# A change to a kernel

A Trainium2 kernel in raw Bass. Each change is traced through the code before it is run; then its result is given, and at the end why.

## The inputs

From the reference program:

~~~python
kernel_name = 'mk_conv_seq_d2_conv_nhwc512_r4_3c9ce2'
~~~

The reference program's inputs, by name, type and shape:

~~~text
x: float32 [4, 32, 32, 128]
L0_conv_attn_mask: float32 [16, 64, 64]
L0_conv_norm1_g: float32 [128]
L0_conv_norm1_b: float32 [128]
L0_conv_qkv_w: float32 [384, 128]
L0_conv_qkv_b: float32 [384]
L0_conv_proj_w: float32 [128, 128]
L0_conv_proj_b: float32 [128]
L0_conv_norm2_g: float32 [128]
L0_conv_norm2_b: float32 [128]
L0_conv_fc1_w: float32 [1024, 128]
L0_conv_fc1_b: float32 [1024]
L0_conv_fc2_w: float32 [128, 512]
L0_conv_fc2_b: float32 [128]
L1_conv_Wq: float32 [128, 16]
L1_conv_bq: float32 [16]
L1_conv_Wk: float32 [128, 16]
L1_conv_bk: float32 [16]
L1_conv_Wv: float32 [128, 128]
L1_conv_bv: float32 [128]
L1_conv_gamma: float32 [1]
~~~

## The kernel

This version passes the check below. Parts that the changes do not touch are left out, as marked.

~~~python
from contextlib import ExitStack
import concourse.bass as bass
import numpy as np
from concourse import mybir
F32 = mybir.dt.float32
F16 = mybir.dt.float16
BF16 = mybir.dt.bfloat16
ALU = mybir.AluOpType
ACT = mybir.ActivationFunctionType
AX = mybir.AxisListType
B, H, W, DIM = 4, 32, 32, 128
WIN, SHIFT = 8, 4
HEADS, HD = 16, 8
NWIN = (H // WIN) * (W // WIN)
WTOK = WIN * WIN
PAIRS = NWIN * B // 2
TOK = B * H * W
CHUNK = 512
CHUNKS = TOK // CHUNK
TPC = CHUNK // 128
HIDDEN = 4 * DIM
HBLK = HIDDEN // 128
# ... lines 23 to 26 left out
WSCALE = 64.0
MSCALE = 256.0
RSCALE = 1024.0
ROWS = 32
HP = HEADS // 2
MAXROW = 3 * HD
def at(start, size):
    return bass.ds(start, size)
def build(nc, t):
    ctx = ExitStack()
    with ctx:
        def sb(name, shape, dt=F32):
            return ctx.enter_context(nc.sbuf_tensor(name, shape, dt))
        def sem(name):
            return ctx.enter_context(nc.semaphore(name))
        qkv_w = sb("qkv_w", [128, 3 * DIM])
        qkv_b = sb("qkv_b", [33, 3 * DIM])
        g1b1 = sb("g1b1", [128, 4])
        gains = sb("gains", [128, 4])
        w_scaled = sb("w_scaled", [128, 2 * HIDDEN])
        b_sum = sb("b_sum", [33, 3 * DIM])
        qkv_w16 = sb("qkv_w16", [128, 2, 3 * DIM], F16)
        qkv_b16 = sb("qkv_b16", [33, 3 * DIM], F16)
        sel33 = sb("sel33", [33, 128], F16)
        rope = sb("rope", [128, 2, 2, HD])
        ident = sb("ident", [128, 128])
        ident16 = sb("ident16", [128, 128], F16)
        identb = sb("identb", [128, 128], BF16)
        proj_w = sb("proj_w", [128, DIM])
        proj_ws = sb("proj_ws", [128, DIM])
        proj_w16 = sb("proj_w16", [128, 2, DIM], F16)
        proj_b = sb("proj_b", [128, DIM])
        fc1_w = sb("fc1_w", [128, 2 * HIDDEN])
        fc1_w16 = sb("fc1_w16", [128, 2, 2 * HIDDEN], F16)
        fc1_b = sb("fc1_b", [128, 2 * HBLK])
        fc1_bias = sb("fc1_bias", [128, 2 * HBLK])
        fc2_w = sb("fc2_w", [128, HBLK, DIM])
        fc2_ws = sb("fc2_ws", [128, HBLK, DIM])
        cols = sb("cols", [128, 4])
        fg_w = sb("fg_w", [128, 2, 64])
        fg_b = sb("fg_b", [64, 4])
        wv = sb("wv", [128, DIM])
        ln_const = sb("ln_const", [128, 3, TPC])
        ones = sb("ones", [128, 128])
        mask_f = sb("mask_f", [128, 2, NWIN, WTOK])
        mask16 = sb("mask16", [128, 3, 2, NWIN, WTOK], BF16)
        mask_max = sb("mask_max", [128, 1])
        mask_any = sb("mask_any", [128, 1])
        x_all = sb("x_all", [128, PAIRS, DIM])
        a_all = sb("a_all", [128, PAIRS, 2, HP, HD])
        until_mlp = ExitStack()
        xn_all = until_mlp.enter_context(nc.sbuf_tensor("xn_all", [128, PAIRS, 2, 128], F16))
        v_hi = until_mlp.enter_context(nc.sbuf_tensor("v_hi", [128, 2, HP, 2, 2, HD + 1], F16))
        v_lo = until_mlp.enter_context(nc.sbuf_tensor("v_lo", [128, 2, HP, 2, 2, HD + 1], F16))
        q_rows = until_mlp.enter_context(nc.sbuf_tensor("q_rows", [128, 2, HEADS, ROWS], F16))
        k_rows = until_mlp.enter_context(nc.sbuf_tensor("k_rows", [128, 2, HEADS, ROWS], F16))
        k_t = until_mlp.enter_context(nc.sbuf_tensor("k_t", [128, 2, 4, 4, 128], F16))
        ps = ctx.enter_context(nc.psum_tensor("ps", [128, 8, 512], F32))
        const_loaded = sem("const_loaded")
        qkv_loaded = sem("qkv_loaded")
        mask_loaded = sem("mask_loaded")
        attn_loaded = sem("attn_loaded")
        rest_loaded = sem("rest_loaded")
        x_loaded = [sem(f"x_loaded{c}") for c in range(CHUNKS)]
        rows_set = sem("rows_set")
        v_set = sem("v_set")
        gains_ready = sem("gains_ready")
        qkv_w_scaled = sem("qkv_w_scaled")
        qkv_w_hi = sem("qkv_w_hi")
        qkv_w_lo = sem("qkv_w_lo")
        qkv_b_sum = sem("qkv_b_sum")
        qkv_b_ready = sem("qkv_b_ready")
        proj_w_scaled = sem("proj_w_scaled")
        proj_w_hi = sem("proj_w_hi")
        proj_w_lo = sem("proj_w_lo")
        mask_hi = sem("mask_hi")
        mask_rest = sem("mask_rest")
        mask_mid = sem("mask_mid")
        mask_lo = sem("mask_lo")
        mask_top = sem("mask_top")
        mask_known = sem("mask_known")
# ... lines 108 to 113 left out
        ln_stats = sem("ln_stats")
        ln_pool = sem("ln_pool")
        ln_rstd = sem("ln_rstd")
        ln_norm = sem("ln_norm")
        ln_hi = sem("ln_hi")
        ln_lo = sem("ln_lo")
        ln_turned = sem("ln_turned")
        ln_ready = sem("ln_ready")
# ... lines 122 to 142 left out
        plo_done = sem("plo_done")
# ... lines 144 to 146 left out
        def wait(eng, s, value):
            if not isinstance(value, int) or value > 0:
                eng.wait_ge(s, value)
# ... lines 150 to 331 stand in the diff
            q_t = tmp("q_t", [128, 2, 4, 128], F16)
            q_t2 = tmp("q_t2", [128, 2, 4, 128], F16)
            mx = tmp("mx", [128, 2, HEADS])
            e_buf = tmp("e_buf", [128, 2, HEADS, WTOK])
            p_hi = tmp("p_hi", [128, 2, HEADS, WTOK], F16)
            p_lo = tmp("p_lo", [128, 2, HEADS, WTOK], F16)
            rec = tmp("rec", [128, 2, HP, 2])
            S_BANK, ST_BANK, QKV_BANK, T1_BANK, T2_BANK, PV_BANK = 0, 2, 4, 5, 6, 7
            qkv_ps = ps[:, QKV_BANK, :]
            v_ps = ps[:, T2_BANK, 256:256 + DIM]
            t1_ps = ps[:, T1_BANK, :].bitcast(F16).rearrange("p (a c q) -> p a c q", a=2, c=4)
            t2_ps = ps[:, T2_BANK, 0:256].bitcast(F16).rearrange("p (c q) -> p c q", c=4)
# ... lines 344 to 352 stand in the diff
                for n in range(LOOP_TO, LAST + 1):
                    body(n, n // 2, n % 2)
            def valid(n, lag):
                return not isinstance(n, int) or 0 <= n - lag < PAIRS
            def turned_keys(copy, u, groups):
                for j in groups:
# ... lines 359 to 368 stand in the diff
                    pe.wait_ge(mask_hi, 1)
                    pe.wait_ge(mask_known, 1)
                    pe.wait_ge(v_set, 4)
                    pe.wait_ge(rows_set, 4)
                    def project(out, i, cols):
                        for n, (xs, ws) in enumerate(((0, 0), (0, 1), (1, 0))):
                            pe.matmul(out, xn_all[:, at(i, 1), xs, :].rearrange("p a q -> p (a q)"),
# ... lines 376 to 390 left out
                    def turn(out, rows):
                        for c in range(4):
                            last = pe.transpose(out[:, c, :], rows[:, 4 * c:4 * c + 4, :].rearrange("p h r -> p (h r)"),
                                                ident16[:])
                        return last
                    def body(n, it, u, parts):
                        v = 1 - u
                        def queries(buf, par):
                            return lambda h, e: buf[:, par, h // 4, 64 * e:64 * e + 64]
                        def keys(par):
# ... lines 401 to 406 stand in the diff
                            wait(pe, ka_ready, n + 1)
                            wait(pe, max_done, n)
                            scores(S_BANK, queries(q_t, u), keys(u), it, 0, parts).then_inc(s_done, 1)
                        if valid(n, 1):
                            wait(pe, q2_ready, n)
                            wait(pe, exp_done, n - 1)
                            scores(ST_BANK, keys(v), queries(q_t2, v), it if u else it - 1, 1, parts).then_inc(st_done, 1)
                        if valid(n, -1):
# ... lines 415 to 418 left out
                            turn(t1_ps[:, 1], k_rows[:, v]).then_inc(t1_done, 1)
                        if isinstance(n, int) and n == PAIRS + 1:
                            pe.wait_ge(rest_loaded, 16 * len(REST))
                            for k in range(2 * HBLK):
                                last = pe.matmul(qkv_ps[:, k:k + 1], fc1_w[:, 128 * k:128 * k + 128], g1b1[:, 3:4],
                                                 start=True, stop=True)
                            last.then_inc(fc1_b_sum, 1)
# ... lines 426 to 431 stand in the diff
                                    last = pe.matmul(out, p[:, v, 2 * hp:2 * hp + 2, :].rearrange("p h q -> p (h q)"),
                                                     w[:, v, hp].rearrange("p e r d -> p (e r d)"),
                                                     start=(k == 0 and hp == 0), stop=(k == 2), skip_group_check=True)
                            last.then_inc(pv_done, 1)
                        if valid(n, 1):
                            wait(pe, vlo_done, n - 1)
                            wait(pe, q2_ready, n)
                            project(v_ps, n - 1, slice(2 * DIM, 3 * DIM)).then_inc(v_done, 1)
                        if valid(n, 0):
                            wait(pe, mlo_done, n + 1)
                            wait(pe, q2_ready, n)
                            turn(t2_ps, q_rows[:, u]).then_inc(t2_done, 1)
# ... lines 444 to 454 stand in the diff
                        if valid(n, -2):
                            dve.wait_ge(qk_done, n + 3)
                            wait(dve, r_done, n + 1)
                            x = qkv_ps[:, 0:2 * DIM].rearrange("p (a h d) -> p a h d", a=2, h=HEADS)
                            for dst, k in ((ta, 0), (tb, 1)):
                                last = dve.tensor_tensor(dst[:, u], x,
                                                         rope[:, k].unsqueeze(2).broadcast_to([128, 2, HEADS, HD]), ALU.mult)
                            last.then_inc(rope_done, 1)
                        if valid(n, 0):
                            dve.wait_ge(s_done, n + 1)
                            dve.tensor_reduce(mx[:, u, :], ps[:, S_BANK:S_BANK + 2, :].rearrange("p b (h k) -> p (b h) k", h=8),
                                              AX.X, ALU.max).then_inc(max_done, 1)
# ... lines 467 to 469 left out
                            dve.tensor_scalar(hi, mx[:, u, :], -1.0 / MSCALE, None, ALU.mult).then_inc(mhi_done, 1)
                            dve.wait_ge(mhi_done, n + 1)
                            dve.scalar_tensor_tensor(out=lo, in0=mx[:, u, :], scalar=-1.0 / MSCALE, in1=hi,
                                                     op0=ALU.mult, op1=ALU.subtract).then_inc(mlo_done, 1)
                        if valid(n, 2):
                            dve.wait_ge(vhi_done, n - 1)
                            for e in range(2):
                                rows = slice(64 * e, 64 * e + 64)
# ... lines 478 to 485 left out
                        if valid(n, 3):
                            i = n - 3
                            dve.wait_ge(pv_done, n - 2)
                            for r in range(2):
                                rows = slice(64 * r, 64 * r + 64)
# ... lines 491 to 493 left out
                            for r in range(2):
                                rows = slice(64 * r, 64 * r + 64)
                                last = dve.tensor_tensor(
                                    a_all[rows, at(i, 1)].rearrange("p a e h d -> p h (a e) d"),
# ... lines 498 to 510 stand in the diff
                            act.wait_ge(st_done, n)
                            wait(act, plo_done, n - 2)
                            act.activation(e_buf[:, v], ps[:, ST_BANK:ST_BANK + 2, :].rearrange("p b (h q) -> p (b h) q", h=8),
                                           ACT.Exp).then_inc(exp_done, 1)
                        if valid(n, -1):
                            act.wait_ge(qt_ready, n + 2)
                            turned_keys(copy, v, (2, 3)).then_inc(ka_ready, 1)
                        if valid(n, 0):
                            act.wait_ge(t2_done, n + 1)
                            copy(q_t2[:, u], t2_ps).then_inc(q2_ready, 1)
                        if valid(n, 1):
                            act.wait_ge(v_done, n)
                            wait(act, pv_done, n - 2)
                            for e in range(2):
                                rows = slice(64 * e, 64 * e + 64)
# ... lines 526 to 528 left out
                        if valid(n, -2):
                            act.wait_ge(r_done, n + 3)
                            copy(q_rows[:, u, :, 0:16].rearrange("p h (r d) -> p h r d", r=2),
                                 rot[:, u, 0].unsqueeze(2).broadcast_to([128, HEADS, 2, HD]))
                            copy(k_rows[:, u].rearrange("p h (r d) -> p h r d", d=HD)[:, :, 0:3:2, :],
                                 rot[:, u, 1].unsqueeze(2).broadcast_to([128, HEADS, 2, HD])).then_inc(hi_done, 1)
                        if valid(n, 1):
# ... lines 536 to 544 stand in the diff
                        if valid(n, -1):
                            pool.wait_ge(hi_done, n + 2)
                            pool.tensor_tensor(q_rows[:, v, :, 16:24], rot[:, v, 0], q_rows[:, v, :, 0:8], ALU.subtract)
                            pool.memset(q_rows[:, v, :, MAXROW:MAXROW + 2], 0.0)
                            pool.tensor_tensor(k_rows[:, v, :, 8:16], rot[:, v, 1], k_rows[:, v, :, 0:8], ALU.subtract)\
                                .then_inc(lo_done, 1)
                        if valid(n, -2):
                            pool.wait_ge(rope_done, n + 3)
                            wait(pool, hi_done, n + 1)
                            pool.tensor_tensor(
                                rot[:, u].rearrange("p a h (s d) -> p (a h) s d", s=2),
                                ta[:, u].rearrange("p a h (s d) -> p (a h) s d", s=2),
                                tb[:, u].rearrange("p a h (s d) -> p (a h) s d", s=2)[:, :, ::-1, :], ALU.add)\
                                .then_inc(r_done, 1)
# ... lines 559 to 565 stand in the diff
        a_lo = sem("a_lo")
        a_turned = sem("a_turned")
# ... lines 568 to 586 left out
        with ExitStack() as st:
            def tmp(name, shape, dt=F32):
                return st.enter_context(nc.sbuf_tensor(name, shape, dt))
# ... lines 590 to 594 left out
            stats = tmp("stats2", [128, 2, TPC, 6])
            mv = tmp("mv2", [128, 2, TPC, 2])
            veps = tmp("veps2", [128, 2, TPC])
            rstd = tmp("rstd2", [128, 2, TPC])
            nmean = tmp("nmean2", [128, 2, TPC])
            nmr = tmp("nmr2", [128, 2, TPC])
# ... lines 601 to 609 left out
            def steps(eng, body, weights=lambda: None):
                body(-1, 1)
                weights()
                for c in range(0, 2):
                    body(c, c % 2)
                with eng.Fori(1, CHUNKS // 2 - 1) as it:
                    for u in range(2):
                        body(it * 2 + u, u)
                for c in range(CHUNKS - 2, CHUNKS + 2):
                    body(c, c % 2)
            def valid(c, lag):
                return not isinstance(c, int) or 0 <= c - lag < CHUNKS
            with nc.Block() as block:
                @block.gpsimd
                def _(pool):
                    pool.wait_ge(norm_done, PAIRS)
                    def body(c, u):
                        v = 1 - u
                        if valid(c, 0):
                            pool.wait_ge(l2_stats, c * 2 + 2)
                            wait(pool, l2_norm, c - 1)
                            pool.tensor_tensor(veps[:, u, :], mv[:, u, :, 1], ln_const[:, 1, :], ALU.add).then_inc(l2_pool, 1)
                            pool.tensor_tensor(nmean[:, u, :], mv[:, u, :, 0], ln_const[:, 2, :], ALU.mult).then_inc(l2_pool, 1)
                            pool.wait_ge(l2_pool, c * 3 + 2)
                            pool.tensor_tensor(rstd[:, u, :], veps[:, u, :], ln_const[:, 0, :], ALU.pow).then_inc(l2_pool, 1)
                            pool.wait_ge(l2_pool, c * 3 + 3)
                            pool.tensor_tensor(nmr[:, u, :], nmean[:, u, :], rstd[:, u, :], ALU.mult).then_inc(l2_rstd, 1)
                        if valid(c, -1):
                            pool.wait_ge(a_hi, c + 2)
                            wait(pool, a_turned, c)
                            pool.tensor_tensor(al[:, v].rearrange("p t d -> p (t d)"),
                                               a_all[:, at(c * TPC + TPC, TPC)].rearrange("p t e h d -> p (t e h d)"),
                                               ah[:, v].rearrange("p t d -> p (t d)"), ALU.subtract).then_inc(a_lo, 1)
                        if valid(c, 0):
                            pool.wait_ge(l2_hi, c + 1)
                            wait(pool, l2_turned, c - 1)
                            pool.tensor_tensor(yl[:, u, :], yn[:, u, :], yh[:, u, :], ALU.subtract).then_inc(l2_lo, 1)
                        if valid(c, -1):
                            wait(pool, x1_ready, c)
                            pool.tensor_tensor(xb[:, v], x_all[:, at(c * TPC + TPC, TPC)],
                                               proj_b[:].unsqueeze(1).broadcast_to([128, TPC, DIM]), ALU.add).then_inc(xb_ready, 1)
                    def weights():
                        pool.wait_ge(fc1_w_hi, 1)
                        pool.tensor_tensor(fc1_w16[:, 1, :], w_scaled[:], fc1_w16[:, 0, :], ALU.subtract).then_inc(fc1_w_lo, 1)
                    steps(pool, body, weights)
                @block.tensor
                def _(pe):
                    pe.wait_ge(norm_done, PAIRS)
                    pe.wait_ge(proj_w_lo, 1)
# ... lines 659 to 724 left out
                def _(dve):
                    def hidden(b, k):
# ... lines 727 to 729 left out
                        dve.scalar_tensor_tensor(out=hid[:, k % 2, :], in0=ps[:, UP_BANK[k % 2], :],
                                                 scalar=fc1_bias[:, k:k + 1], in1=sg[:, k % 2, :], op0=ALU.add,
                                                 op1=ALU.mult).then_inc(h_done, 1)
                    def body(c, u):
                        v = 1 - u
                        if valid(c, 0):
# ... lines 736 to 738 left out
                            dve.scalar_tensor_tensor(out=x1[:, u].rearrange("p t q -> p (t q)"), in0=ps[:, PRJ_BANK, :],
                                                     scalar=1.0 / WSCALE, in1=xb[:, u].rearrange("p t q -> p (t q)"),
                                                     op0=ALU.mult, op1=ALU.add).then_inc(x1_ready, 1)
# ... lines 742 to 783 left out
                def _(act):
                    act.wait_ge(norm_done, PAIRS)
                    def gate(b, k):
                        act.wait_ge(gate_done, b * HBLK + k + 1)
                        wait(act, h_done, b * HBLK + k - 1)
                        act.activation(sg[:, k % 2, :], ps[:, GATE_BANK[k % 2], :], ACT.Silu,
                                       bias=fc1_bias[:, HBLK + k:HBLK + k + 1], scale=1.0 / WSCALE).then_inc(silu_done, 1)
                    def body(c, u):
                        v = 1 - u
                        if valid(c, 2):
                            act.wait_ge(mlp_done, c - 1)
                            act.activation(x2_all[:, :, at(c * 2 - 4, 2), :],
                                           ps[:, OUT_BANK, :].rearrange("p (w b q) -> p b w q", w=2, b=B),
                                           ACT.Identity, bias=cols[:, 0:1], scale=1.0).then_inc(x2_done, 1)
                        if valid(c, 1):
                            gate(c - 1, 0)
                            gate(c - 1, 1)
                        if valid(c, -1):
                            wait(act, a_turned, c)
                            wait(act, a_lo, c)
                            act.activation(ah[:, v].rearrange("p t d -> p (t d)"),
                                           a_all[:, at(c * TPC + TPC, TPC)].rearrange("p t e h d -> p (t e h d)"), ACT.Copy)\
                                .then_inc(a_hi, 1)
                        if valid(c, 1):
                            gate(c - 1, 2)
                        if valid(c, 0):
                            act.wait_ge(l2_norm, c + 1)
                            wait(act, l2_turned, c - 1)
                            act.activation(yh[:, u, :], yn[:, u, :], ACT.Copy).then_inc(l2_hi, 1)
                        if valid(c, 1):
                            gate(c - 1, 3)
                    def weights():
                        act.activation(w_scaled[:], fc1_w[:], ACT.Identity, bias=0.0, scale=gains[:, 2:3])\
                            .then_inc(fc1_w_scaled, 1)
                        act.wait_ge(fc1_w_scaled, 1)
                        act.wait_ge(fc1_b_ready, 2)
                        act.activation(fc1_w16[:, 0, :], w_scaled[:], ACT.Copy).then_inc(fc1_w_hi, 1)
                        act.activation(fc2_ws[:].rearrange("p k d -> p (k d)"), fc2_w[:].rearrange("p k d -> p (k d)"), ACT.Copy,
                                       scale=1.0 / WSCALE).then_inc(fc2_w_ready, 1)
                    steps(act, body, weights)
# ... lines 824 to 850 left out
            def tmp(name, shape, dt=F32):
                return st.enter_context(nc.sbuf_tensor(name, shape, dt))
# ... lines 853 to 876 left out
            def steps(eng, body):
                body(-1, -1, 1, False, True)
                with eng.Fori(0, (B - 2) // 2) as it:
                    for u in range(2):
                        body(it * 2 + u, it, u, True, True)
                body(B - 2, B // 2 - 1, 0, True, True)
                body(B - 1, B // 2 - 1, 1, True, False)
            with nc.Block() as block:
                @block.gpsimd
                def _(pool):
                    for k, (rows, value) in enumerate(((f_rows[64:128], 0.0), (g_rows[64:128], 0.0), (mh[:], 0.0),
                                                       (g_rows[64:65], MSCALE), (g_rows[96:97], 1.0))):
                        wait(pool, pads_set, k)
                        pool.memset(rows, value).then_inc(pads_set, 1)
                    def fixed_place(b, u):
                        pool.tensor_copy(xs[:, u], x2_all[:, at(b, 1)].rearrange("p a w q -> p (a w q)")).then_inc(xs_ready, 1)
                    def body(b, half, u, cur, nxt):
                        if not cur:
                            pool.wait_ge(pads_set, 5)
                            pool.wait_ge(x2_done, CHUNKS)
                            for k in range(2):
                                fixed_place(k, k)
                            return
                        if not isinstance(b, int) or b + 2 < B:
                            pool.wait_ge(xg_done, b + 1)
                            fixed_place(b + 2, u)
                    steps(pool, body)
# ... lines 904 to 1064 left out
                def _(sp):
                    for u in range(2):
                        sp.sem_inc(stored[u], 32)
                    def body(b, half, u, cur, nxt):
                        if cur:
                            for k in range(2):
                                sp.wait_ge(o_ready, b * 2 + k + 1)
                                sp.dma_start(t["out"][at(b, 1), :, 512 * k:512 * k + 512].rearrange("a p n -> (a p) n"),
                                             ob[:, u, 512 * k:512 * k + 512]).then_inc(stored[u], 16)
                    steps(sp, body)
                    for u in range(2):
                        sp.wait_ge(stored[u], 32 * (B // 2 + 1))
# ... lines 1077 to 1081 left out
    rows = np.broadcast_to(ang[:, None, :], (WIN, WIN, d1)).reshape(WTOK, d1)
    cols = np.broadcast_to(ang[None, :, :], (WIN, WIN, d1)).reshape(WTOK, d1)
# ... lines 1084 to 1088 left out
    both = np.stack([table * HD ** -0.5, table], 2)
    both = np.concatenate([both, both], 1)
# ... lines 1091 to 1104 left out
    qkv_w, qkv_b = L0("qkv_w"), L0("qkv_b")
    proj = L0("proj_w")[:, ch].T
    mask = L0("attn_mask")
    both = np.stack([mask.transpose(1, 0, 2), mask.transpose(2, 0, 1)], 1)
    fc1_b = L0("fc1_b").reshape(2 * HBLK, 128).T
# ... lines 1110 to 1131 left out
        "fg_w": np.stack([np.tile(L1("Wq"), (1, 4)), np.tile(L1("Wk"), (1, 4))], 1),
        "fg_b": np.stack([np.tile(L1("bq"), 4), np.tile(L1("bk"), 4), lo_f, lo_g], 1),
# ... lines 1134 to 1148 left out
~~~

## The check

Each version is built for the chip and then run in the instruction-level simulator with its race detector on. The run must end, and the outputs must be finite and agree with the reference within bounds. A version can fail by a data race, a semaphore race, a deadlock, NaN or inf, wrong values, a read of memory that it has not written, or a refusal by the build. The simulator fills memory that was never written with NaN and refuses most reads of bytes that still belong to an earlier tile.

## Change 1, to the kernel above

~~~diff
--- before.py
+++ after.py
@@ -150,182 +150,17 @@
         with ExitStack() as st:
             def tmp(name, shape, dt=F32):
                 return st.enter_context(nc.sbuf_tensor(name, shape, dt))
-            stats = tmp("stats", [128, 2, TPC, 6])
-            mv = tmp("mv", [128, 2, TPC, 2])
-            veps = tmp("veps", [128, 2, TPC])
-            rstd = tmp("rstd", [128, 2, TPC])
-            nmean = tmp("nmean", [128, 2, TPC])
-            nmr = tmp("nmr", [128, 2, TPC])
+            stats = tmp("stats", [128, CHUNKS, TPC, 6])
+            mv = tmp("mv", [128, CHUNKS, TPC, 2])
+            veps = tmp("veps", [128, CHUNKS, TPC])
+            rstd = tmp("rstd", [128, CHUNKS, TPC])
+            nmean = tmp("nmean", [128, CHUNKS, TPC])
+            nmr = tmp("nmr", [128, CHUNKS, TPC])
             warm = tmp("warm", [128, 1])
             xn = tmp("xn", [128, 2, CHUNK])
             xh = tmp("xh", [128, 2, CHUNK], F16)
             xl = tmp("xl", [128, 2, CHUNK], F16)
             mrest = tmp("mrest", [128, 2, NWIN, WTOK])
-            ATTN = ((sel33, "sel33"), (rope, "rope"), (identb, "identb"), (proj_w, "proj_w"))
-            REST = ((fc1_w, "fc1_w"), (fc1_b, "fc1_b"), (fc2_w, "fc2_w"), (ident, "ident"), (proj_b, "proj_b"),
-                    (cols, "cols"), (fg_w, "fg_w"), (fg_b, "fg_b"), (wv, "wv"), (ones, "ones"))
-            with nc.Block() as block:
-                @block.sync
-                def _(sp):
-                    for c in range(CHUNKS):
-                        sp.dma_start(x_all[:, TPC * c:TPC * c + TPC, :],
-                                     t["x"][:, TPC * c:TPC * c + TPC, :]).then_inc(x_loaded[c], 16)
-                    for dst, name in REST:
-                        sp.dma_start(dst[:], t[name]).then_inc(rest_loaded, 16)
-                @block.scalar
-                def _(act):
-                    for dst, name in ((ln_const, "ln_const"), (ident16, "ident16")):
-                        act.dma_start(dst[:], t[name]).then_inc(const_loaded, 16)
-                    for dst, name in ((g1b1, "g1b1"), (qkv_w, "qkv_w"), (qkv_b, "qkv_b")):
-                        act.dma_start(dst[:], t[name]).then_inc(qkv_loaded, 16)
-                    act.dma_start(mask_f[:], t["mask"]).then_inc(mask_loaded, 16)
-                    for dst, name in ATTN:
-                        act.dma_start(dst[:], t[name]).then_inc(attn_loaded, 16)
-                    def copy(out, in_):
-                        return act.activation(out, in_, ACT.Copy)
-                    act.wait_ge(v_set, 4)
-                    act.activation(warm[:], v_hi[:, 0, 0, 0, 0, 0:1], ACT.Exp)
-                    for c in range(CHUNKS + 1):
-                        if c < CHUNKS:
-                            act.wait_ge(ln_norm, c + 1)
-                            if c >= 2:
-                                act.wait_ge(ln_turned, c - 1)
-                                act.wait_ge(ln_lo, c - 1)
-                            copy(xh[:, c % 2, :], xn[:, c % 2, :]).then_inc(ln_hi, 1)
-                        if c >= 1:
-                            act.wait_ge(ln_turned, c)
-                            copy(xn_all[:, TPC * c - TPC:TPC * c].rearrange("p t s q -> p (t s q)"),
-                                 ps[:, (c - 1) % 2, :].bitcast(F16)).then_inc(ln_ready, 1)
-                        if c == 0:
-                            act.wait_ge(gains_ready, 1)
-                            act.activation(w_scaled[:, 0:3 * DIM], qkv_w[:], ACT.Identity, bias=0.0, scale=gains[:, 0:1])\
-                                .then_inc(qkv_w_scaled, 1)
-                            act.wait_ge(qkv_w_scaled, 1)
-                            copy(qkv_w16[:, 0, :], w_scaled[:, 0:3 * DIM]).then_inc(qkv_w_hi, 1)
-                        if c == 2:
-                            act.wait_ge(mask_loaded, 16)
-                            copy(mask16[:, 0], mask_f[:]).then_inc(mask_hi, 1)
-                        if c == 4:
-                            act.wait_ge(mask_rest, 1)
-                            copy(mask16[:, 1], mrest[:]).then_inc(mask_mid, 1)
-                        if c == 5:
-                            act.wait_ge(attn_loaded, 16 * len(ATTN))
-                            act.activation(proj_ws[:], proj_w[:], ACT.Copy, scale=WSCALE).then_inc(proj_w_scaled, 1)
-                            act.wait_ge(proj_w_scaled, 1)
-                            copy(proj_w16[:, 0, :], proj_ws[:]).then_inc(proj_w_hi, 1)
-                @block.vector
-                def _(dve):
-                    for rows in (k_t, q_rows, k_rows):
-                        dve.memset(rows[:].bitcast(F32), 0.0).then_inc(rows_set, 1)
-                    dve.wait_ge(rows_set, 3)
-                    dve.memset(k_rows[:, :, :, MAXROW:MAXROW + 2], MSCALE).then_inc(rows_set, 1)
-                    def norm(c):
-                        dve.wait_ge(ln_rstd, c + 1)
-                        if c >= 2:
-                            dve.wait_ge(ln_lo, c - 1)
-                            dve.wait_ge(ln_hi, c - 1)
-                        for k in range(TPC):
-                            last = dve.tensor_scalar(xn[:, c % 2, 128 * k:128 * k + 128], x_all[:, TPC * c + k, :],
-                                                     rstd[:, c % 2, k:k + 1], nmr[:, c % 2, k:k + 1], ALU.mult, ALU.add)
-                        last.then_inc(ln_norm, 1)
-                    for c in range(CHUNKS + 1):
-                        if c < CHUNKS:
-                            dve.wait_ge(x_loaded[c], 16)
-                            if c >= 2:
-                                dve.wait_ge(ln_rstd, c - 1)
-                            for k in range(TPC):
-                                last = dve.bn_stats(stats[:, c % 2, k, :], x_all[:, TPC * c + k, :])
-                            last.then_inc(ln_stats, 1)
-                            dve.wait_ge(ln_stats, 2 * c + 1)
-                            for k in range(TPC):
-                                last = dve.bn_aggr(mv[:, c % 2, k, :], stats[:, c % 2, k, :])
-                            last.then_inc(ln_stats, 1)
-                        if c == 1:
-                            dve.wait_ge(qkv_loaded, 48)
-                            dve.tensor_scalar(gains[:], g1b1[:], WSCALE, None, ALU.mult).then_inc(gains_ready, 1)
-                        if c >= 1:
-                            norm(c - 1)
-                        if c == 3:
-                            dve.wait_ge(qkv_b_sum, 1)
-                            dve.tensor_tensor(b_sum[:], ps[0:33, 2, 0:3 * DIM], qkv_b[:], ALU.add).then_inc(qkv_b_ready, 1)
-                            dve.wait_ge(qkv_b_ready, 1)
-                            dve.tensor_scalar(qkv_b16[:], b_sum[:], WSCALE, None, ALU.mult).then_inc(qkv_b_ready, 1)
-                            dve.wait_ge(qkv_b_ready, 2)
-                            dve.scalar_tensor_tensor(out=qkv_b16[32:33, :], in0=b_sum[32:33, :], scalar=WSCALE,
-                                                     in1=qkv_b16[32:33, :], op0=ALU.mult, op1=ALU.subtract)\
-                                .then_inc(qkv_b_ready, 1)
-                        if c == 4:
-                            dve.wait_ge(mask_hi, 1)
-                            dve.tensor_tensor(mrest[:], mask_f[:], mask16[:, 0], ALU.subtract).then_inc(mask_rest, 1)
-                        if c == 7:
-                            dve.wait_ge(mask_mid, 1)
-                            dve.tensor_reduce(mask_max[:], mask16[:, 1, 0].rearrange("p w k -> p (w k)"), AX.X, ALU.max,
-                                              apply_absolute_value=True).then_inc(mask_top, 1)
-                @block.gpsimd
-                def _(pool):
-                    for k, (part, value) in enumerate(((v_hi[:], 0.0), (v_lo[:], 0.0),
-                                                       (v_hi[0:64, :, :, 0, :, HD:HD + 1], WSCALE),
-                                                       (v_hi[64:128, :, :, 1, :, HD:HD + 1], WSCALE))):
-                        if k >= 1:
-                            pool.wait_ge(v_set, k)
-                        pool.memset(part, value).then_inc(v_set, 1)
-                    pool.wait_ge(v_set, 4)
-                    pool.wait_ge(const_loaded, 32)
-                    for c in range(CHUNKS + 1):
-                        if c < CHUNKS:
-                            pool.wait_ge(ln_stats, 2 * c + 2)
-                            if c >= 2:
-                                pool.wait_ge(ln_norm, c - 1)
-                            pool.tensor_tensor(veps[:, c % 2, :], mv[:, c % 2, :, 1], ln_const[:, 1, :], ALU.add)\
-                                .then_inc(ln_pool, 1)
-                            pool.tensor_tensor(nmean[:, c % 2, :], mv[:, c % 2, :, 0], ln_const[:, 2, :], ALU.mult)\
-                                .then_inc(ln_pool, 1)
-                            pool.wait_ge(ln_pool, 3 * c + 2)
-                            pool.tensor_tensor(rstd[:, c % 2, :], veps[:, c % 2, :], ln_const[:, 0, :], ALU.pow)\
-                                .then_inc(ln_pool, 1)
-                            pool.wait_ge(ln_pool, 3 * c + 3)
-                            pool.tensor_tensor(nmr[:, c % 2, :], nmean[:, c % 2, :], rstd[:, c % 2, :], ALU.mult)\
-                                .then_inc(ln_rstd, 1)
-                        if c >= 1:
-                            i = c - 1
-                            pool.wait_ge(ln_hi, i + 1)
-                            if i >= 2:
-                                pool.wait_ge(ln_turned, i - 1)
-                            pool.tensor_tensor(xl[:, i % 2, :], xn[:, i % 2, :], xh[:, i % 2, :], ALU.subtract)\
-                                .then_inc(ln_lo, 1)
-                        if c == 3:
-                            pool.wait_ge(qkv_w_hi, 1)
-                            pool.tensor_tensor(qkv_w16[:, 1, :], w_scaled[:, 0:3 * DIM], qkv_w16[:, 0, :], ALU.subtract)\
-                                .then_inc(qkv_w_lo, 1)
-                    pool.wait_ge(proj_w_hi, 1)
-                    pool.tensor_tensor(proj_w16[:, 1, :], proj_ws[:], proj_w16[:, 0, :], ALU.subtract).then_inc(proj_w_lo, 1)
-                    pool.wait_ge(mask_top, 1)
-                    pool.partition_all_reduce(mask_any[:], mask_max[:], 128, bass.bass_isa.ReduceOp.max)\
-                        .then_inc(mask_known, 1)
-                    pool.wait_ge(mask_known, 1)
-                    with pool.If(pool.value_load(mask_any[0:1, 0:1].bitcast(mybir.dt.int32)) > 0):
-                        pool.tensor_tensor(mask16[:, 2].rearrange("p s w k -> p (s w k)"),
-                                           mrest[:].rearrange("p s w k -> p (s w k)"),
-                                           mask16[:, 1].rearrange("p s w k -> p (s w k)"), ALU.subtract).then_inc(mask_lo, 1)
-                @block.tensor
-                def _(pe):
-                    pe.wait_ge(const_loaded, 32)
-                    for c in range(CHUNKS):
-                        pe.wait_ge(ln_lo, c + 1)
-                        if c >= 2:
-                            pe.wait_ge(ln_ready, c - 1)
-                        out = ps[:, c % 2, :].bitcast(F16).rearrange("p (t s q) -> p t s q", s=2, t=TPC)
-                        for s, src in enumerate((xh, xl)):
-                            for k in range(TPC):
-                                last = pe.transpose(out[:, k, s, :], src[:, c % 2, 128 * k:128 * k + 128], ident16[:])
-                        last.then_inc(ln_turned, 1)
-                        if c == 0:
-                            pe.wait_ge(qkv_loaded, 48)
-                            pe.matmul(ps[0:33, 2, 0:3 * DIM], g1b1[:, 1:2].broadcast_to([128, 33]), qkv_w[:], start=True,
-                                      stop=True).then_inc(qkv_b_sum, 1)
-        with ExitStack() as st:
-            def tmp(name, shape, dt=F32):
-                return st.enter_context(nc.sbuf_tensor(name, shape, dt))
             ta = tmp("ta", [128, 2, 2, HEADS, HD])
             tb = tmp("tb", [128, 2, 2, HEADS, HD])
             rot = tmp("rot", [128, 2, 2, HEADS, HD])
@@ -344,9 +179,14 @@
             pv_ps = ps[:, PV_BANK, 0:HP * 4 * (HD + 1)].rearrange("p (h e r d) -> p h e r d", h=HP, e=2, r=2)
             FIRST, LAST = -2, PAIRS + 2
             LOOP_FROM, LOOP_TO = 4, PAIRS - 2
-            def steps(eng, body):
+            EARLY = 2
+            def steps(eng, body, norm, turn):
                 for n in range(FIRST, LOOP_FROM):
+                    if n - FIRST + EARLY < CHUNKS:
+                        turn(n - FIRST + EARLY)
                     body(n, n // 2, n % 2)
+                    if n - FIRST + EARLY + 1 < CHUNKS:
+                        norm(n - FIRST + EARLY + 1)
                 with eng.Fori(LOOP_FROM // 2, LOOP_TO // 2) as it:
                     for u in range(2):
                         body(it * 2 + u, it, u)
@@ -359,10 +199,35 @@
                     rows = slice(ROWS * j, ROWS * j + ROWS)
                     last = copy(k_t[rows, u, j], t1_ps[rows, 1])
                 return last
+            ATTN = ((sel33, "sel33"), (rope, "rope"), (identb, "identb"), (proj_w, "proj_w"))
+            REST = ((fc1_w, "fc1_w"), (fc1_b, "fc1_b"), (fc2_w, "fc2_w"), (ident, "ident"), (proj_b, "proj_b"),
+                    (cols, "cols"), (fg_w, "fg_w"), (fg_b, "fg_b"), (wv, "wv"), (ones, "ones"))
+            def nothing(c):
+                pass
             with nc.Block() as block:
+                @block.sync
+                def _(sp):
+                    for c in range(CHUNKS):
+                        sp.dma_start(x_all[:, TPC * c:TPC * c + TPC, :],
+                                     t["x"][:, TPC * c:TPC * c + TPC, :]).then_inc(x_loaded[c], 16)
+                    for dst, name in REST:
+                        sp.dma_start(dst[:], t[name]).then_inc(rest_loaded, 16)
                 @block.tensor
                 def _(pe):
-                    pe.wait_ge(ln_ready, CHUNKS)
+                    def ln_turn(c):
+                        pe.wait_ge(ln_lo, c + 1)
+                        wait(pe, ln_ready, c)
+                        out = ps[:, PV_BANK, :].bitcast(F16).rearrange("p (t s q) -> p t s q", s=2, t=TPC)
+                        for s, src in enumerate((xh, xl)):
+                            for k in range(TPC):
+                                last = pe.transpose(out[:, k, s, :], src[:, c % 2, 128 * k:128 * k + 128], ident16[:])
+                        last.then_inc(ln_turned, 1)
+                    pe.wait_ge(const_loaded, 32)
+                    ln_turn(0)
+                    pe.wait_ge(qkv_loaded, 48)
+                    pe.matmul(ps[0:33, S_BANK, 0:3 * DIM], g1b1[:, 1:2].broadcast_to([128, 33]), qkv_w[:], start=True,
+                              stop=True).then_inc(qkv_b_sum, 1)
+                    ln_turn(1)
                     pe.wait_ge(qkv_w_lo, 1)
                     pe.wait_ge(qkv_b_ready, 3)
                     pe.wait_ge(attn_loaded, 16 * len(ATTN))
@@ -401,6 +266,7 @@
                             return lambda h, e: k_t[:, par, h % 4, h // 4, 64 * e:64 * e + 64]
                         if valid(n, -2):
                             wait(pe, rope_done, n + 2)
+                            pe.wait_ge(ln_ready, (n + 2) // TPC + 1 if isinstance(n, int) and n < LOOP_FROM else CHUNKS)
                             project(qkv_ps[:, 0:2 * DIM], n + 2, slice(0, 2 * DIM)).then_inc(qk_done, 1)
                         if valid(n, 0):
                             wait(pe, kd_ready, n + 1)
@@ -426,6 +292,7 @@
                         if valid(n, 3):
                             wait(pe, plo_done, n - 2)
                             wait(pe, norm_done, n - 3)
+                            pe.wait_ge(ln_ready, CHUNKS)
                             for hp in range(HP):
                                 out = pv_ps[:, hp].rearrange("p e r d -> p (e r d)")
                                 for k, (p, w) in enumerate(((p_hi, v_hi), (p_hi, v_lo), (p_lo, v_hi))):
@@ -444,11 +311,58 @@
                     rest = pe.value_load(mask_any[0:1, 0:1].bitcast(mybir.dt.int32))
                     with pe.If(rest > 0):
                         pe.wait_ge(mask_lo, 1)
-                        steps(pe, lambda n, it, u: body(n, it, u, 3))
+                        steps(pe, lambda n, it, u: body(n, it, u, 3), nothing, ln_turn)
                     with pe.If(rest < 1):
-                        steps(pe, lambda n, it, u: body(n, it, u, 1))
+                        steps(pe, lambda n, it, u: body(n, it, u, 1), nothing, ln_turn)
                 @block.vector
                 def _(dve):
+                    for rows in (k_t, q_rows, k_rows):
+                        dve.memset(rows[:].bitcast(F32), 0.0).then_inc(rows_set, 1)
+                    dve.wait_ge(rows_set, 3)
+                    dve.memset(k_rows[:, :, :, MAXROW:MAXROW + 2], MSCALE).then_inc(rows_set, 1)
+                    def ln_stats_of(c):
+                        dve.wait_ge(x_loaded[c], 16)
+                        for k in range(TPC):
+                            last = dve.bn_stats(stats[:, c, k, :], x_all[:, TPC * c + k, :])
+                        last.then_inc(ln_stats, 1)
+                        dve.wait_ge(ln_stats, 2 * c + 1)
+                        for k in range(TPC):
+                            last = dve.bn_aggr(mv[:, c, k, :], stats[:, c, k, :])
+                        last.then_inc(ln_stats, 1)
+                    def ln_norm_of(c):
+                        dve.wait_ge(ln_rstd, c + 1)
+                        if c >= 2:
+                            dve.wait_ge(ln_lo, c - 1)
+                            dve.wait_ge(ln_hi, c - 1)
+                        for k in range(TPC):
+                            last = dve.tensor_scalar(xn[:, c % 2, 128 * k:128 * k + 128], x_all[:, TPC * c + k, :],
+                                                     rstd[:, c, k:k + 1], nmr[:, c, k:k + 1], ALU.mult, ALU.add)
+                        last.then_inc(ln_norm, 1)
+                    ln_stats_of(0)
+                    ln_stats_of(1)
+                    dve.wait_ge(qkv_loaded, 48)
+                    dve.tensor_scalar(gains[:], g1b1[:], WSCALE, None, ALU.mult).then_inc(gains_ready, 1)
+                    ln_norm_of(0)
+                    ln_stats_of(2)
+                    ln_norm_of(1)
+                    ln_stats_of(3)
+                    dve.wait_ge(qkv_b_sum, 1)
+                    dve.tensor_tensor(b_sum[:], ps[0:33, S_BANK, 0:3 * DIM], qkv_b[:], ALU.add).then_inc(qkv_b_ready, 1)
+                    ln_norm_of(2)
+                    dve.wait_ge(qkv_b_ready, 1)
+                    dve.tensor_scalar(qkv_b16[:], b_sum[:], WSCALE, None, ALU.mult).then_inc(qkv_b_ready, 1)
+                    dve.wait_ge(qkv_b_ready, 2)
+                    dve.scalar_tensor_tensor(out=qkv_b16[32:33, :], in0=b_sum[32:33, :], scalar=WSCALE,
+                                             in1=qkv_b16[32:33, :], op0=ALU.mult, op1=ALU.subtract).then_inc(qkv_b_ready, 1)
+                    dve.wait_ge(mask_hi, 1)
+                    dve.tensor_tensor(mrest[:], mask_f[:], mask16[:, 0], ALU.subtract).then_inc(mask_rest, 1)
+                    ln_stats_of(4)
+                    ln_stats_of(5)
+                    dve.wait_ge(mask_mid, 1)
+                    dve.tensor_reduce(mask_max[:], mask16[:, 1, 0].rearrange("p w k -> p (w k)"), AX.X, ALU.max,
+                                      apply_absolute_value=True).then_inc(mask_top, 1)
+                    ln_stats_of(6)
+                    ln_stats_of(7)
                     dve.wait_ge(attn_loaded, 16 * len(ATTN))
                     def body(n, it, u):
                         v = 1 - u
@@ -498,13 +412,49 @@
                                     pv_ps[rows, :, :, r, 0:HD],
                                     rec[rows, v].unsqueeze(3).broadcast_to([64, HP, 2, HD]), ALU.mult)
                             last.then_inc(norm_done, 1)
-                    steps(dve, body)
+                    steps(dve, body, ln_norm_of, nothing)
                 @block.scalar
                 def _(act):
-                    act.wait_ge(rows_set, 4)
-                    act.wait_ge(v_set, 4)
+                    for dst, name in ((ln_const, "ln_const"), (ident16, "ident16")):
+                        act.dma_start(dst[:], t[name]).then_inc(const_loaded, 16)
+                    for dst, name in ((g1b1, "g1b1"), (qkv_w, "qkv_w"), (qkv_b, "qkv_b")):
+                        act.dma_start(dst[:], t[name]).then_inc(qkv_loaded, 16)
+                    act.dma_start(mask_f[:], t["mask"]).then_inc(mask_loaded, 16)
+                    for dst, name in ATTN:
+                        act.dma_start(dst[:], t[name]).then_inc(attn_loaded, 16)
                     def copy(out, in_):
                         return act.activation(out, in_, ACT.Copy)
+                    def ln_hi_of(c):
+                        act.wait_ge(ln_norm, c + 1)
+                        if c >= 2:
+                            act.wait_ge(ln_turned, c - 1)
+                            act.wait_ge(ln_lo, c - 1)
+                        copy(xh[:, c % 2, :], xn[:, c % 2, :]).then_inc(ln_hi, 1)
+                    def ln_turned_of(c):
+                        act.wait_ge(ln_turned, c + 1)
+                        copy(xn_all[:, TPC * c:TPC * c + TPC].rearrange("p t s q -> p (t s q)"),
+                             ps[:, PV_BANK, :].bitcast(F16)).then_inc(ln_ready, 1)
+                    act.wait_ge(v_set, 4)
+                    act.wait_ge(rows_set, 4)
+                    act.activation(warm[:], v_hi[:, 0, 0, 0, 0, 0:1], ACT.Exp)
+                    ln_hi_of(0)
+                    act.wait_ge(gains_ready, 1)
+                    act.activation(w_scaled[:, 0:3 * DIM], qkv_w[:], ACT.Identity, bias=0.0, scale=gains[:, 0:1])\
+                        .then_inc(qkv_w_scaled, 1)
+                    act.wait_ge(qkv_w_scaled, 1)
+                    copy(qkv_w16[:, 0, :], w_scaled[:, 0:3 * DIM]).then_inc(qkv_w_hi, 1)
+                    ln_hi_of(1)
+                    ln_turned_of(0)
+                    act.wait_ge(mask_loaded, 16)
+                    copy(mask16[:, 0], mask_f[:]).then_inc(mask_hi, 1)
+                    ln_turned_of(1)
+                    ln_hi_of(2)
+                    act.wait_ge(mask_rest, 1)
+                    copy(mask16[:, 1], mrest[:]).then_inc(mask_mid, 1)
+                    act.wait_ge(attn_loaded, 16 * len(ATTN))
+                    act.activation(proj_ws[:], proj_w[:], ACT.Copy, scale=WSCALE).then_inc(proj_w_scaled, 1)
+                    act.wait_ge(proj_w_scaled, 1)
+                    copy(proj_w16[:, 0, :], proj_ws[:]).then_inc(proj_w_hi, 1)
                     def body(n, it, u):
                         v = 1 - u
                         if valid(n, 1):
@@ -536,9 +486,55 @@
                             act.wait_ge(exp_done, n)
                             wait(act, pv_done, n - 2)
                             copy(p_hi[:, v], e_buf[:, v]).then_inc(phi_done, 1)
-                    steps(act, body)
+                    steps(act, body, ln_hi_of, ln_turned_of)
                 @block.gpsimd
                 def _(pool):
+                    for k, (part, value) in enumerate(((v_hi[:], 0.0), (v_lo[:], 0.0),
+                                                       (v_hi[0:64, :, :, 0, :, HD:HD + 1], WSCALE),
+                                                       (v_hi[64:128, :, :, 1, :, HD:HD + 1], WSCALE))):
+                        if k >= 1:
+                            pool.wait_ge(v_set, k)
+                        pool.memset(part, value).then_inc(v_set, 1)
+                    pool.wait_ge(v_set, 4)
+                    pool.wait_ge(const_loaded, 32)
+                    def ln_rstd_of(c):
+                        pool.wait_ge(ln_stats, 2 * c + 2)
+                        pool.tensor_tensor(veps[:, c, :], mv[:, c, :, 1], ln_const[:, 1, :], ALU.add).then_inc(ln_pool, 1)
+                        pool.tensor_tensor(nmean[:, c, :], mv[:, c, :, 0], ln_const[:, 2, :], ALU.mult).then_inc(ln_pool, 1)
+                        pool.wait_ge(ln_pool, 3 * c + 2)
+                        pool.tensor_tensor(rstd[:, c, :], veps[:, c, :], ln_const[:, 0, :], ALU.pow).then_inc(ln_pool, 1)
+                        pool.wait_ge(ln_pool, 3 * c + 3)
+                        pool.tensor_tensor(nmr[:, c, :], nmean[:, c, :], rstd[:, c, :], ALU.mult).then_inc(ln_rstd, 1)
+                    def ln_lo_of(c):
+                        pool.wait_ge(ln_hi, c + 1)
+                        if c >= 2:
+                            pool.wait_ge(ln_turned, c - 1)
+                        pool.tensor_tensor(xl[:, c % 2, :], xn[:, c % 2, :], xh[:, c % 2, :], ALU.subtract)\
+                            .then_inc(ln_lo, 1)
+                    ln_rstd_of(0)
+                    ln_rstd_of(1)
+                    ln_lo_of(0)
+                    ln_rstd_of(2)
+                    ln_lo_of(1)
+                    pool.wait_ge(qkv_w_hi, 1)
+                    pool.tensor_tensor(qkv_w16[:, 1, :], w_scaled[:, 0:3 * DIM], qkv_w16[:, 0, :], ALU.subtract)\
+                        .then_inc(qkv_w_lo, 1)
+                    ln_rstd_of(3)
+                    ln_lo_of(2)
+                    ln_rstd_of(4)
+                    ln_rstd_of(5)
+                    pool.wait_ge(mask_top, 1)
+                    pool.partition_all_reduce(mask_any[:], mask_max[:], 128, bass.bass_isa.ReduceOp.max)\
+                        .then_inc(mask_known, 1)
+                    ln_rstd_of(6)
+                    ln_rstd_of(7)
+                    pool.wait_ge(proj_w_hi, 1)
+                    pool.tensor_tensor(proj_w16[:, 1, :], proj_ws[:], proj_w16[:, 0, :], ALU.subtract).then_inc(proj_w_lo, 1)
+                    pool.wait_ge(mask_known, 1)
+                    with pool.If(pool.value_load(mask_any[0:1, 0:1].bitcast(mybir.dt.int32)) > 0):
+                        pool.tensor_tensor(mask16[:, 2].rearrange("p s w k -> p (s w k)"),
+                                           mrest[:].rearrange("p s w k -> p (s w k)"),
+                                           mask16[:, 1].rearrange("p s w k -> p (s w k)"), ALU.subtract).then_inc(mask_lo, 1)
                     pool.wait_ge(rows_set, 4)
                     def body(n, it, u):
                         v = 1 - u
@@ -559,7 +555,7 @@
                         if valid(n, 2):
                             pool.wait_ge(phi_done, n - 1)
                             pool.tensor_tensor(p_lo[:, u], e_buf[:, u], p_hi[:, u], ALU.subtract).then_inc(plo_done, 1)
-                    steps(pool, body)
+                    steps(pool, body, ln_lo_of, nothing)
         until_mlp.close()
         x2_all = sb("x2_all", [128, B, NWIN, WTOK])
         a_hi = sem("a_hi")
~~~

### Trace

1. Hunks in order.
- Scratch: `stats`, `mv`, `veps`, `rstd`, `nmean`, `nmr` go from 2 slots to CHUNKS = 8. The whole first Block and the closing of its stack vanish, so LayerNorm scratch and attention scratch live together.
- `steps` gains `norm` and `turn` with EARLY = 2.
- One Block now holds sync, tensor, vector, scalar and gpsimd. The DMAs move in.
- PE: `ln_turn` writes PV_BANK (7) instead of banks 0 and 1; the bias matmul moves from bank 2 to S_BANK (0); new `ln_ready` waits appear before `project` and before PV.
- DVE, ACT and Pool get unrolled prologues, with chunks 3..7 finished inside `steps`.

2. Space. LayerNorm scratch: stats 768, mv 256, four of 128, xn 4096, xh 2048, xl 2048, mrest 8192, about 18 KB. Attention scratch: ta, tb, rot, q_t, q_t2 at 2048 each, e_buf 8192, p_hi and p_lo 4096 each, small ones, about 27 KB. The printed persistent tensors come to about 112 KB (x_all, a_all, xn_all 16 KB each, mask16 12 KB). Near 157 KB against roughly 208 KB: no limit is close.

3. Which chunks does each callback cover? n runs -2..3. `turn(n+4)` gives 2..7; `norm(n+5)` gives 3..7 and then 8, which the guard drops. Prologues: PE turns 0, 1; ACT hi 0, 1, 2 and turned 0, 1; DVE norm 0, 1, 2 and stats 0..7; Pool rstd 0..7 and lo 0, 1, 2. Each chunk occurs exactly once per engine, ascending, so the counts `ln_pool` 3c+2, `ln_stats` 2c+1 and `ln_rstd` c+1 match their increments.

4. Does the prologue deadlock? DVE memsets, stats 0 and 1, gains, then `ln_norm_of(0)` needs `ln_rstd` 1, which Pool gives after v_set and const_loaded. ACT needs v_set 4, rows_set 4, then `ln_norm` 1; it gives ln_hi 1. Pool lo 0 gives ln_lo 1. PE `ln_turn(0)` runs, then the bias matmul gives qkv_b_sum, which DVE awaits only after stats 3, and Pool's rstd 1 before lo 0 needs only stats 1. DVE norm 2 needs `ln_rstd` 3: Pool computes it after lo 0. Next DVE waits mask_hi: ACT reaches it after hi 1 (norm 1) and turned 0. It runs.

5. Continuing: ACT turned 1 needs PE `ln_turn(1)`: ln_lo 2 and ln_ready 1. Pool lo 1 needs only ln_hi 2. ACT hi 2 needs ln_norm 3, which DVE issued before its mask_hi wait. Then mask_rest is met, mask_mid follows, DVE reduces and gives mask_top. Pool before mask_top: qkv_w_hi, rstd 3, lo 2 (ln_hi 3), rstd 4 and 5, whose stats DVE issues before its mask_mid wait. So mask_known arrives, PE passes, and no cycle exists here. Pool's proj_w_hi wait depends only on ACT.

6. Do the interleaved callbacks form a cycle? PE `ln_turn(n+4)` before body(n) needs ln_lo n+5: chunks 2 from the prologue, later ones from Pool after body(n-1), which needs ACT hi after body(n-1) and DVE norm after body(n-1). So every body(n-1) must finish without PE body(n). Same-trip waits: DVE `qk_done, n + 3` is met by PE body(n), Pool `rope_done, n + 3` by DVE body(n), ACT `r_done, n + 3` by Pool body(n), Pool `hi_done, n + 2` by ACT body(n-1), ACT `st_done, n` and `v_done, n` by PE body(n), DVE `pv_done, n - 2` by PE body(n). None of the printed waits looks ahead a trip. The waits in left-out lines (such as the qt_ready producer) are not touched by the diff. Acyclic as printed.

7. Trips by hand. n = -2: PE turn(2) waits ln_lo 3 and ln_ready 2, both prologue products; project 0 waits ln_ready 1. n = 0: turn(4) waits ln_lo 5 (Pool after body(-1)) and ln_ready 4, from ACT `ln_turned_of(3)` ahead of its body(-1). n = 3: turn(7) waits ln_lo 8 after Pool body(2); project 5 waits ln_ready 2. From n = 4 the wait is 8, met by ACT ahead of body(3). The loop rows xn_all 6.. are thus all written.

8. Does bank 7 collide? The Trainium skill's PSUM page forbids two engines in one bank and quadrant together. PE's turn(c) waits `ln_ready` c, so ACT's copy of c-1 has finished; ACT waits `ln_turned` c+1. The first PV write is at n = 3, after turn(7) and after `pe.wait_ge(ln_ready, CHUNKS)`. DVE reads pv_ps after pv_done. The first PV matmul carries `start`, clearing the bank's bits. Closed by that CHUNKS wait.

9. Bank 0: the bias matmul writes partitions 0..32; DVE reads after qkv_b_sum; the first scores come after PE's `qkv_b_ready` 3, which DVE raises after waiting on the read's own increment. Ordered.

10. Two-slot buffers. xn slot c%2 is rewritten after ln_lo c-1 and ln_hi c-1, covering both readers of c-2. xh waits ln_turned c-1 and ln_lo c-1; xl waits ln_turned c-1. For c = 3 these mean chunk 1 is turned and subtracted. The 8-slot statistics are never reused, which is why the removed `ln_rstd` and `ln_norm` guards leave no hazard.

11. What did the old block boundary order? k_t, q_rows, k_rows memsets: ACT and Pool both wait rows_set 4; DVE waits rows_set 3 itself before its own writes; PE waits 4. v_hi and v_lo memsets: ACT waits v_set 4, and DVE's v_lo writes follow vhi_done from ACT, so they inherit it. rope: DVE waits attn_loaded. ident16: const_loaded 32 on PE. mask16 term 0: mask_hi; term 1 through mask_mid, mask_top, mask_known; term 2 through mask_lo. Weights: qkv_w_lo and qkv_b_ready. proj weights: the wait proj_w_lo stays in the later block. rest_loaded is still awaited by PE at n = PAIRS + 1.

12. Names: `steps` takes a parameter `turn` that is in use only inside `steps`, apart from PE's `turn`; body still closes over its own. PE passes `nothing` and `ln_turn`; all four call sites pass four arguments. Both `If` arms emit `ln_turn`, only one executes, and the counts hold. Inside Fori, `isinstance(n, int)` fails and CHUNKS is used. Operands keep their kinds: Pool touches only SBUF.

13. Weighing: no fault found. The riskiest new access is PV_BANK shared between LayerNorm transposes and PV sums, closed by `pe.wait_ge(ln_ready, CHUNKS)`; next is the merged schedule, whose waits all point back or to the same trip. Left-out lines keep some doubt. The forecast is a pass.

Verdict before the run: it passes the check (chance of passing: 88 in 100).

### Result

The version passed the check.

## Why change 1 passed

A near version failed with a data race:

~~~text
PsumBankConflict: PSUM bank conflict (core 0): PE WRITE(ps) and the earlier Activation READ(ps) both use PSUM bank 7, partitions 0-31, and nothing orders them: the earlier instruction is Activation instruction #61 and engine PE is only synchronized with Activation instructions through #60.
Prior Instruction I-3059 : ACT Activation wait:S[ln_turned]>=7 out=[dt.float16@xn_all_set+6144:[[8192, 128], [1, 1024]]] in=[dt.float16@ps_set+7168:[[8192, 128], [1, 1024]], 0, 1, 0] func=ActivationFunctionType.Copy  update:S[ln_ready]++1
[cut]
~~~

From that version to this one:

~~~diff
--- before.py
+++ after.py
@@ -183,9 +183,9 @@
             def steps(eng, body, norm, turn):
                 for n in range(FIRST, LOOP_FROM):
+                    if n - FIRST + EARLY < CHUNKS:
+                        turn(n - FIRST + EARLY)
                     body(n, n // 2, n % 2)
                     if n - FIRST + EARLY + 1 < CHUNKS:
                         norm(n - FIRST + EARLY + 1)
-                    if n - FIRST + EARLY < CHUNKS:
-                        turn(n - FIRST + EARLY)
                 with eng.Fori(LOOP_FROM // 2, LOOP_TO // 2) as it:
                     for u in range(2):
@@ -293,4 +293,5 @@
                             wait(pe, plo_done, n - 2)
                             wait(pe, norm_done, n - 3)
+                            pe.wait_ge(ln_ready, CHUNKS)
                             for hp in range(HP):
                                 out = pv_ps[:, hp].rearrange("p e r d -> p (e r d)")
~~~

Bank 7 now carries both the LayerNorm transposes and the PV sums, and three engines touch it, so PE must not start PV while ACT still copies a turned chunk out. `pe.wait_ge(ln_ready, CHUNKS)` orders the first PV, at n = 3, after all eight copies. The wait can be met because `turn(n - FIRST + EARLY)` stands before `body`: PE turns chunk 7, and ACT copies it, ahead of their own body(3).

In the near version `turn` came after `body`, and PV had no such wait. The message's ACT read waits `S[ln_turned]>=7`, so it is the copy of chunk 6, turned after body(2). PE then went into body(3), whose PV waited only on `plo_done` (the `norm_done` value, n - 3, is 0 there, so `wait` issues nothing). The printed part of the message does not name the PE write; PV at n = 3 is the likely one, since `ln_turn(7)` waits for that copy through `ln_ready`.

The two hunks work together. With the wait alone, body(3) would wait for chunk 7, which PE turns only after body(3): a deadlock (not run).

The rule, in the message and in the Trainium skill's PSUM page, is that two engines may not use one bank and the same partitions unordered. On trn2 the page gives an error and wrong data for such an overlap.

The trace in hindsight. The forecast was right. Step 8 decided it with the CHUNKS wait, and steps 3, 6 and 7 showed that the wait can be met, since the turns run ahead of the bodies. Step 12 is false in "all four call sites": there are five, two on PE and one each on DVE, ACT and Pool, all with four arguments. Step 1 is false in "chunks 3..7 finished inside `steps`" for ACT: its copy of chunk 2 out of PSUM also runs there, as `turn` gives 2..7. Step 6 left the left-out waits open, and step 11 rests on DVE's v_lo writes, which stand in left-out lines. The pass settles both for the simulator.

To carry over. When two phases are merged and one PSUM bank is given to both, check that the later phase's first write waits for the earlier phase's last reader on another engine, and that this reader's producer is issued ahead of the wait on the waiting engine.
